# A change to a kernel

A Trainium2 kernel in raw Bass. Each change is traced through the code before it is run; then its result is given, and at the end why.

## The inputs

The reference program's inputs, by name, type and shape:

~~~text
x: float32 [32, 128, 128]
ctx_2048: float32 [32, 128, 256]
L0_attn_attn_mask: int32 [2, 256]
L0_attn_W_q: float32 [16, 128, 64]
L0_attn_W_k: float32 [16, 128, 64]
L0_attn_W_v: float32 [16, 128, 64]
L0_attn_W_o: float32 [16, 64, 128]
L0_attn_b_q: float32 [16, 64]
L0_attn_b_k: float32 [16, 64]
L0_attn_b_v: float32 [16, 64]
L0_attn_b_o: float32 [128]
L0_attn_ln_w: float32 [128]
L0_attn_ln_b: float32 [128]
L0_xattn_w_qkv: float32 [384, 128]
L0_xattn_w_proj: float32 [128, 128]
L0_xattn_b_proj: float32 [128]
L0_ffn_gate_w: float32 [8, 128]
L0_ffn_gate_proj_w: float32 [8, 256, 128]
L0_ffn_up_proj_w: float32 [8, 256, 128]
L0_ffn_down_proj_w: float32 [8, 128, 256]
~~~

## The kernel

This version passes the check below. Parts that the changes do not touch are left out, as marked.

~~~python
from contextlib import ExitStack
import concourse.bass as bass
from concourse import mybir
F32 = mybir.dt.float32
BF16 = mybir.dt.bfloat16
F16 = mybir.dt.float16
I32 = mybir.dt.int32
ALU = mybir.AluOpType
ACT = mybir.ActivationFunctionType
AX_X = mybir.AxisListType.X
P = 128
NB = 32
D = 128
H = 16
E1 = 64
PAIRS = H // 2
G1 = 4
HPG = H // G1
E2 = D // H
HALVES = 2
UNITS = 4
ROWS = 32
SHIFT = 16.0
X2_SCALE = 16.0
W2_SCALE = 16.0
QKV_SCALE = X2_SCALE * W2_SCALE
KEYS2 = 2 * P
NE = 8
HID = 256
HT = HID // P
TOPK = 2
TOKENS = NB * P
CAPACITY = int(1.25 * TOKENS / NE)
CB = 4
NC = NB // CB
LISTS = TOPK * NE
LT = CAPACITY // P
SLOTS = LISTS * CAPACITY
ROW = D + 2
NOWHERE = 1 << 20
CHUNKS = ((0, 3), (3, 2))
UNITS_OF_ROWS = LISTS * len(CHUNKS)
YB = 5
ROUTED = ((0, 6), (6, 6), (12, 6), (18, 6), (24, 4), (28, 2), (30, 1), (31, 1))
RANKS = 3 * P + NE
EPS = 1e-5
X1_SCALE = 16.0
NORM_SCALE = 256.0
W_SCALE = 256.0
H_SCALE = 16.0
Z_SCALE = 4.0
MASKED = -3.0e38
def weight_banks(e):
    return ((0, 1), (2, 3), (4, 5), (0, 1))[e] if e < 4 else (5, 5)
def routed(b, lag):
    return [(t, b0, n) for t, (b0, n) in enumerate(ROUTED) if b == b0 + n + 2 + lag]
def scattered(b, g):
    return [(t, b0 + q // 2, q % 2) for t, (b0, n) in enumerate(ROUTED)
            for q in (4 * (b - b0 - n - 5) + g,) if 0 <= q < 2 * n]
def unit_of(n):
    l, c = divmod(n, len(CHUNKS))
    first, tiles = CHUNKS[c]
    return l, c, l % NE, l // NE, first, tiles
def rows_sent(n):
    return 16 * sum(unit_of(m)[5] for m in range(n % YB, n + 1, YB))
def peel(body, b, steps):
    body(b, b % 2, lambda k: 0 <= b + k < NB, steps)
def run_batches(eng, first, last, body, steps, after={}):
    for b in range(first, 3):
        peel(body, b, steps)
        if b in after:
            after[b]()
    for b in range(3, last):
        peel(body, b, steps)
def run_joined(self_attention, cross_attention):
    for b, ahead in ((NB - 2, -2), (NB - 1, -1)):
        for g in range(G1):
            peel(self_attention, b, (g,))
            peel(cross_attention, ahead, (g,))
    peel(self_attention, NB, range(G1))
def unit_heads(u):
    return [(t, l) for t in (2 * (u // 2), 2 * (u // 2) + 1) for l in (2 * (u % 2), 2 * (u % 2) + 1)]
def back(b, parity, g, k, n):
    off, unit = divmod(g - k, n)
    return off, unit, (parity + off) % 2
def build(nc, x, ctx, W_q, W_k, W_v, W_o, b_q, b_k, b_v, b_o, ln_w, ln_b, w_qkv, w_proj, b_proj,
          gate_w, gate_proj_w, up_proj_w, down_proj_w, out):
    es = ExitStack()
    with es:
        def sb(name, shape, dt=F32):
            return es.enter_context(nc.sbuf_tensor(name, shape, dt))
        def sem(name):
            return es.enter_context(nc.semaphore(name))
        es.enter_context(nc.allow_non_contiguous_dma(reason="small weights and biases, loaded once"))
        x_all = sb("x_all", [P, NB, D])
# ... lines 96 to 133 left out
        running = sb("running", [P, 2, LISTS])
        limit = sb("limit", [P, LISTS])
        blank = sb("blank", [P, ROW], I32)
        rev_i = sb("rev_i", [P, NE], I32)
        rev = sb("rev", [P, NE])
        raw_s = sb("raw_s", [P, 5, P])
        raw_gu = sb("raw_gu", [P, 2 * NE * HT, P])
# ... lines 141 to 198 left out
        slot_ids = sb("slot_ids", [P, LISTS, LT], I32)
        slot_weights = sb("slot_weights", [P, LISTS, LT])
        idle = sb("idle", [P, 1])
        rows_in = w1[:, :, :, :, :].rearrange("p a i h e -> p (a i h e)").bitcast(F32)[:, 0:3 * LT * ROW].rearrange(
            "p (a j w) -> p a j w", a=3, w=ROW)
# ... lines 204 to 207 left out
        h_hi, h_lo = hidden[:, 0, :, :, :], hidden[:, 1, :, :, :]
        y_sb = wo_all[:, :, :, :].rearrange("p a t q -> p (a t q)")[:, 0:YB * 3 * D].rearrange(
            "p (a j d) -> p a j d", a=YB, j=3)
        y_in = raw_gu
        bv_wide = probsT[:, 0:2, :].rearrange("p a q -> p (a q)")
        z_aug = zT[:, 0:4, :].rearrange("p t q -> p (t q)")
        raw_d = kT[:, :, :, :].rearrange("p a t q -> p (a t) q")
        ps = [es.enter_context(nc.psum_tensor(f"ps{i}", [P, 512], F32)) for i in range(8)]
        slots = nc.dram_tensor("slots", (SLOTS, ROW), F32).ap()
        y_part = [nc.dram_tensor(f"y_part{k}", (TOKENS, D), F32).ap() for k in range(TOPK)]
        alone = sem("alone")
        const_filled = sem("const_filled"); const_ready = sem("const_ready"); masks_ready = sem("masks_ready")
        x_first_loaded = sem("x_first_loaded"); x_rest_loaded = sem("x_rest_loaded")
# ... lines 221 to 230 left out
        raw_experts_loaded = sem("raw_experts_loaded"); raw_s_transposed = sem("raw_s_transposed")
        raw_s_taken = sem("raw_s_taken"); weights_high = sem("weights_high")
        weights_transposed = sem("weights_transposed"); weights_split = sem("weights_split")
        blank_ready = sem("blank_ready"); slots_blank = sem("slots_blank"); y_zeroed = sem("y_zeroed")
        sa_stats = sem("sa_stats"); sa_mean_var = sem("sa_mean_var"); sa_var_eps = sem("sa_var_eps")
        sa_rstd = sem("sa_rstd")
        sa_bias_added = sem("sa_bias_added"); sa_norm = sem("sa_norm")
# ... lines 238 to 274 left out
        hidden_ready = sem("hidden_ready"); hidden_high = sem("hidden_high"); hidden_split = sem("hidden_split")
        expert_output = sem("expert_output"); y_ready = sem("y_ready")
        y_sent = [sem(f"y_sent{i}") for i in range(YB)]
        y_loaded = [sem(f"y_loaded{i}") for i in range(NC)]; y_added = sem("y_added")
        stored = sem("stored")
        block = es.enter_context(nc.Block())
        out_r = out.rearrange("b t d -> t b d")
        def bcast(ap, n):
            return ap.unsqueeze(2).to_broadcast([ap.shape[0], ap.shape[1], n])
        @block.sync
        def _(sp):
            xr = x.rearrange("b t d -> t b d")
            sp.dma_start(x_all[:, 0:4, :], xr[:, 0:4, :]).then_inc(x_first_loaded, 16)
            for dst, src, loaded in ((wq, W_q, qkv_loaded[0]), (wk, W_k, qkv_loaded[1]), (wv, W_v, qkv_loaded[2])):
                sp.dma_start(dst[:, :, :], src.rearrange("h d e -> d h e")).then_inc(loaded, 16)
            for a in range(2):
                wo_r = W_o.rearrange("(t a) e d -> a e t d", a=2)
                sp.dma_start(wo[64 * a:64 * a + 64, :, :], wo_r[a]).then_inc(wo_loaded, 16)
            sp.dma_start(raw_s[:, 0:3, :], w_qkv.rearrange("(c p) d -> p c d", p=P)).then_inc(raw_s_loaded, 16)
            sp.dma_start(raw_s[:, 3, :], w_proj).then_inc(raw_s_loaded, 16)
            sp.dma_start(raw_s[0:NE, 4, :], gate_w).then_inc(raw_s_loaded, 16)
            sp.dma_start(x_all[:, 4:NB, :], xr[:, 4:NB, :]).then_inc(x_rest_loaded, 16)
            sp.wait_ge(blank_ready, 3)
            sp.dma_start(slots.rearrange("(p j) w -> p j w", p=P),
                         blank[:, :].bitcast(F32).unsqueeze(1).to_broadcast([P, SLOTS // P, ROW])).then_inc(slots_blank, 16)
            for k in range(TOPK):
                sp.dma_start(y_part[k].rearrange("(p j) d -> p j d", p=P),
                             blank[:, 0:D].bitcast(F32).unsqueeze(1).to_broadcast([P, NB, D])).then_inc(y_zeroed, 16)
            def context(b, parity, valid, steps):
                if valid(1):
                    n, np_ = b + 1, (parity + 1) % 2
                    if valid(0):
                        sp.wait_ge(context_loaded, 16 * n)
                    if valid(-1):
                        sp.wait_ge(ca_context_keys, n - 1)
                        sp.wait_ge(ca_context_values, n - 1)
                    sp.dma_start(ctx_row[:, np_, :], ctx[n, :, :]).then_inc(context_loaded, 16)
            run_batches(sp, -1, NB - 1, context, None)
            sp.wait_ge(sa_z_in_bank, HALVES * NB)
            tiles = NE * HT
            sp.dma_start(raw_gu[:, 0:tiles, :],
                         gate_proj_w.rearrange("e (c p) d -> p (e c) d", p=P)).then_inc(raw_experts_loaded, 16)
            sp.dma_start(raw_gu[:, tiles:2 * tiles, :],
                         up_proj_w.rearrange("e (c p) d -> p (e c) d", p=P)).then_inc(raw_experts_loaded, 16)
            sp.dma_start(raw_d.rearrange("p (e c) h -> p e (c h)", c=HT),
                         down_proj_w.rearrange("e d h -> d e h")).then_inc(raw_experts_loaded, 16)
            def wait_sent(last):
                for n in range(max(0, last - YB + 1), last + 1):
                    sp.wait_ge(y_sent[n % YB], rows_sent(n))
            def load_output(k):
                yr = y_part[k].rearrange("(b p) d -> p b d", p=P)
                for c in range(NC):
                    if k > 0:
                        sp.wait_ge(y_added, c + 1)
                    sp.dma_start(y_in[:, CB * c:CB * c + CB, :], yr[:, CB * c:CB * c + CB, :]).then_inc(y_loaded[c], 16)
            sp.wait_ge(rows_scattered, 16 * NB * TOPK)
            for l in range(LISTS):
                if l >= 3:
                    sp.wait_ge(xg_in_bank, 2 * (l - 3) + 2)
                    sp.wait_ge(meta_taken, 2 * (l - 3) + 2)
                if l == NE + 5:
                    wait_sent(2 * NE - 1)
                    load_output(0)
                own = slots[l * CAPACITY:(l + 1) * CAPACITY, :].rearrange("(p j) w -> p j w", p=P)
                sp.dma_start(rows_in[:, l % 3, :, :], own).then_inc(rows_loaded[l % 3], 16)
            wait_sent(UNITS_OF_ROWS - 1)
            load_output(1)
            for c in range(NC):
                sp.wait_ge(y_added, NC + c + 1)
                sp.dma_start(out_r[:, CB * c:CB * c + CB, :], x_all[:, CB * c:CB * c + CB, :]).then_inc(stored, 16)
            sp.wait_ge(stored, 16 * NC)
        @block.gpsimd
        def _(pool):
# ... lines 348 to 354 left out
            nc.gpsimd.affine_select(out=ident[:, :], in_=ident[:, :], compare_op=ALU.not_equal, fill=1.0,
                                    base=0, pattern=[[-1, P]], channel_multiplier=1).then_inc(const_ready, 1)
            nc.gpsimd.affine_select(out=causal[:, :, :], in_=causal[:, :, :], compare_op=ALU.is_ge,
                                    fill=MASKED, base=0, pattern=[[0, HPG], [-1, P]],
                                    channel_multiplier=1).then_inc(const_ready, 1)
            nc.gpsimd.affine_select(out=hmask[:, :, :], in_=hmask[:, :, :], compare_op=ALU.is_ge, fill=0.0, base=0,
                                    pattern=[[-32, 4], [-E2, 4]], channel_multiplier=1).then_inc(const_ready, 1)
            nc.gpsimd.iota(rev_i[:, :], pattern=[[-1, NE]], base=NE, channel_multiplier=0).then_inc(const_ready, 1)
            nc.gpsimd.affine_select(out=upto[:, :], in_=upto[:, :], compare_op=ALU.is_ge, fill=0.0, base=0,
                                    pattern=[[1, P]], channel_multiplier=-1).then_inc(const_ready, 1)
            pool.wait_ge(const_ready, 5)
            nc.gpsimd.tensor_copy(rev[:, :], rev_i[:, :]).then_inc(const_ready, 1)
            nc.gpsimd.affine_select(out=hmask[:, :, :], in_=hmask[:, :, :], compare_op=ALU.is_ge, fill=0.0, base=E2 - 1,
                                    pattern=[[32, 4], [E2, 4]], channel_multiplier=-1).then_inc(const_ready, 1)
            nc.gpsimd.tensor_copy(ident_b[:, :], ident[:, :]).then_inc(const_ready, 1)
            nc.gpsimd.tensor_copy(ident_h[:, :], ident[:, :]).then_inc(const_ready, 1)
            def self_attention(b, parity, valid, steps):
                for g in steps:
# ... lines 373 to 387 left out
                    if valid(2):
                        n = b + 2
                        if g == 0:
                            pool.wait_ge(sa_mean_var, n + 1)
                            pool.sem_inc(alone)
                            nc.gpsimd.tensor_scalar(ve[:, 0:1], mv[:, 0, 1:2], 1.0 + EPS, EPS ** 2,
                                                    ALU.mult, ALU.add).then_inc(sa_var_eps, 1)
                            pool.wait_ge(sa_var_eps, n + 1)
                            nc.gpsimd.tensor_tensor(rstd[:, 0:1], ve[:, 0:1], neg_half[:, :],
                                                    ALU.pow).then_inc(sa_rstd, 1)
                    if valid(0) and g == 3:
                        if not valid(-1):
                            pool.wait_ge(bo_ready, 1)
                        pool.wait_ge(sa_norm, b + 1)
                        nc.gpsimd.tensor_tensor(x_all[:, b, :], x_all[:, b, :], bo[:, :], ALU.add).then_inc(sa_bias_added, 1)
            def cross_attention(b, parity, valid, steps):
                for g in steps:
# ... lines 405 to 413 left out
                    if g == 1 and valid(-3):
# ... lines 415 to 417 left out
                        nc.gpsimd.tensor_scalar(ve[:, 3:4], mv[:, 3, 1:2], EPS, NORM_SCALE ** -2,
                                                ALU.add, ALU.mult).then_inc(ff_var_eps, 1)
                        pool.wait_ge(ff_var_eps, n + 1)
                        nc.gpsimd.tensor_tensor(rstd[:, 3:4], ve[:, 3:4], neg_half[:, :], ALU.pow).then_inc(ff_rstd, 1)
# ... lines 422 to 427 left out
                    if g == 2 and valid(2):
                        n = b + 2
                        pool.wait_ge(ca_mean_var, n + 1)
                        pool.sem_inc(alone)
                        nc.gpsimd.tensor_scalar(ve[:, 2:3], mv[:, 2, 1:2], EPS, None, ALU.add).then_inc(ca_var_eps, 1)
                        pool.wait_ge(ca_var_eps, n + 1)
                        nc.gpsimd.tensor_tensor(rstd[:, 2:3], ve[:, 2:3], neg_half[:, :], ALU.pow).then_inc(ca_rstd, 1)
# ... lines 435 to 459 left out
                    if g == 3 and valid(2):
                        n = b + 2
                        pool.wait_ge(ca_norm, n + 1)
                        nc.gpsimd.tensor_tensor(x_all[:, n, :], x_all[:, n, :], bp[:, :], ALU.add).then_inc(ca_bias_added, 1)
                    for t, m, k in scattered(b, g):
                        pool.wait_ge(slots_ready, t + 1)
                        pool.wait_ge(row_weights_ready, t + 1)
                        pool.wait_ge(ff_x_split, m + 1)
                        pool.wait_ge(slots_blank, 16)
                        nc.gpsimd.indirect_dma_start(slots, bass.IndirectOffsetOnAxis(ap=slot[:, m, k:k + 1], axis=0),
                                                     rows[:, m, k:k + ROW], None, bounds_check=SLOTS - 1,
                                                     oob_is_err=False).then_inc(rows_scattered, 16)
            def prepare():
                nc.gpsimd.memset(va[:, :, :, :, :], 0.0).then_inc(values_zeroed, 1)
                nc.gpsimd.memset(keys4[:, :, :, :], SHIFT)
                nc.gpsimd.memset(padded[:, :, :, :], 0.0)
                nc.gpsimd.memset(blank[:, 0:D], 0).then_inc(blank_ready, 1)
                nc.gpsimd.memset(blank[:, D:ROW], NOWHERE).then_inc(blank_ready, 1)
                nc.gpsimd.iota(row_ids, pattern=[[P, NB]], base=0, channel_multiplier=1).then_inc(blank_ready, 1)
                nc.gpsimd.iota(base_i[:, :], pattern=[[CAPACITY, LISTS]], base=-1, channel_multiplier=0).then_inc(blank_ready, 1)
                pool.wait_ge(blank_ready, 4)
                nc.gpsimd.tensor_copy(running[:, 0, :], base_i[:, :]).then_inc(blank_ready, 1)
                pool.wait_ge(blank_ready, 5)
                nc.gpsimd.tensor_scalar(limit[:, :], running[:, 0, :], float(CAPACITY), None, ALU.add).then_inc(blank_ready, 1)
                pool.wait_ge(values_zeroed, 1)
                nc.gpsimd.memset(va[:, :, :, :, E2:E2 + 1], 1.0).then_inc(values_zeroed, 1)
                pool.wait_ge(values_zeroed, 2)
                pool.wait_ge(row_biases_loaded, 32)
            run_batches(pool, -2, NB - 2, self_attention, range(G1), {-2: prepare})
            run_joined(self_attention, cross_attention)
            run_batches(pool, 0, NB + 6, cross_attention, range(UNITS))
            pool.wait_ge(y_zeroed, 16 * TOPK)
            def keep_meta(l):
                k = l // NE
                pool.wait_ge(rows_loaded[l % 3], 16 * (l // 3 + 1))
                nc.gpsimd.tensor_copy(slot_ids[:, l, :], rows_in[:, l % 3, :, ROW - 1 - k].bitcast(I32)).then_inc(meta_taken, 1)
                nc.gpsimd.tensor_copy(slot_weights[:, l, :], rows_in[:, l % 3, :, k * (ROW - 1)]).then_inc(meta_taken, 1)
            for l in range(3):
                keep_meta(l)
            for n in range(UNITS_OF_ROWS):
                l, c, e, k, first, tiles = unit_of(n)
                pool.wait_ge(meta_taken, 2 * l + 2)
                pool.wait_ge(y_ready, n + 1)
                for j in range(tiles):
                    nc.gpsimd.indirect_dma_start(y_part[k], bass.IndirectOffsetOnAxis(ap=slot_ids[:, l, first + j:first + j + 1], axis=0),
                                                 y_sb[:, n % YB, j, :], None, bounds_check=TOKENS - 1,
                                                 oob_is_err=False).then_inc(y_sent[n % YB], 16)
                if c == 0 and l + 3 < LISTS:
                    keep_meta(l + 3)
        @block.scalar
        def _(act):
            act.dma_start(raw_ln[0:1, :], ln_w.rearrange("(o n) -> o n", o=1)).then_inc(ln_loaded, 16)
            act.dma_start(raw_ln[1:2, :], ln_b.rearrange("(o n) -> o n", o=1)).then_inc(ln_loaded, 16)
            for i, src in enumerate((b_q, b_k, b_v)):
                act.dma_start(raw_b[:, i, :], src.rearrange("(t a) e -> t (a e)", a=2)).then_inc(biases_loaded, 16)
            act.dma_start(bo[:, :], b_o.rearrange("(o n) -> o n", o=1).to_broadcast([P, D])).then_inc(row_biases_loaded, 16)
            act.dma_start(bp[:, :], b_proj.rearrange("(o n) -> o n", o=1).to_broadcast([P, D])).then_inc(row_biases_loaded, 16)
            for i, w in enumerate((wq, wk, wv)):
                act.wait_ge(qkv_loaded[i], 16)
# ... lines 519 to 522 left out
                def copy_transposed(g):
                    off, u, _ = back(b, parity, g, 2, G1)
                    if valid(off):
                        act.wait_ge(sa_pT_in_bank, G1 * (b + off) + u + 1)
                        nc.scalar.copy(probsT[:, u, :], ps[6][:, :]).then_inc(sa_pT_taken, 1)
                def exponentials(u):
                    if valid(0):
                        act.wait_ge(sa_max, G1 * b + u + 1)
                        for i in range(HPG):
                            last = nc.scalar.activation(probs[:, u, i * P:(i + 1) * P],
                                                        ps[u][:, i * P:(i + 1) * P], ACT.Exp,
                                                        bias=nmax[:, u, i:i + 1])
                        last.then_inc(sa_exp, 1)
# ... lines 536 to 612 left out
            def take_weights(e, part):
                bank = ps[weight_banks(e)[part]]
                tiles = (slice(0, 2 * HT), slice(2 * HT, 3 * HT))[part]
                act.wait_ge(weights_transposed, 2 * e + part + 1)
                nc.scalar.activation(w_hi[:, e, tiles, :], bank[:, 0:(tiles.stop - tiles.start) * P], ACT.Copy,
                                     scale=W_SCALE).then_inc(weights_high, 1)
# ... lines 619 to 628 left out
            def take_rows(l):
                act.wait_ge(xg_in_bank, 2 * l + 1)
                first, tiles = CHUNKS[0]
                nc.scalar.copy(xg[:, l % 2, :, 0:tiles * P], ps[4][:, 0:tiles * P].bitcast(F16).rearrange(
                    "p (a q) -> p a q", a=2)).then_inc(xg_taken, 1)
# ... lines 634 to 652 left out
        def _(dve):
            dve.wait_ge(ln_transposed, 1)
            nc.vector.tensor_scalar(lnwb[:, :], ps[1][:, 0:2], X1_SCALE, None, ALU.mult).then_inc(ln_ready, 1)
            dve.wait_ge(ln_ready, 1)
            def self_attention(b, parity, valid, steps):
                def maximum(u):
                    if valid(0):
                        dve.wait_ge(sa_scores, HALVES * b + u // 2 + 1)
                        nc.vector.reduce_max(nmax[:, u, :], ps[u][:, :].rearrange("p (h k) -> p h k", h=HPG),
                                             AX_X, negate=True).then_inc(sa_max, 1)
                def sums(off, u):
                    if valid(off):
                        t = G1 * (b + off) + u
                        dve.wait_ge(sa_exp, t + 1)
                        nc.vector.reduce_sum(rsum[:, u, :], probs[:, u, :].rearrange("p (h k) -> p h k", h=HPG),
                                             AX_X).then_inc(sa_sums, 1)
                        dve.wait_ge(sa_sums, t + 1)
                        nc.vector.reciprocal(rinv[:, u, :], rsum[:, u, :]).then_inc(sa_inverse_sums, 1)
                for g in steps:
                    if g == 3 and valid(2):
# ... lines 673 to 675 left out
                        nc.vector.tensor_scalar(xT[:, :], ps[7][:, 0:P], lnwb[:, 0:1], lnwb[:, 1:2],
                                                ALU.mult, ALU.add).then_inc(sa_xT_taken, 1)
                    if g == 0:
                        maximum(0)
# ... lines 680 to 731 left out
            def prepare():
                dve.wait_ge(biases_transposed, 1)
                nc.vector.tensor_scalar(bq[:, :], ps[1][:, 0:PAIRS], E1 ** -0.5, None, ALU.mult)
                nc.vector.tensor_copy(bk[:, :], ps[1][:, PAIRS:2 * PAIRS])
                nc.vector.tensor_copy(bv[:, :], ps[1][:, 2 * PAIRS:3 * PAIRS]).then_inc(biases_ready, 1)
                dve.wait_ge(biases_ready, 1)
                for i, w in enumerate((wq, wk, wv)):
                    dve.wait_ge(w1_high_ready, i + 1)
                    nc.vector.scalar_tensor_tensor(out=w1_lo[:, i, :, :], in0=w[:, :, :], scalar=W_SCALE,
                                                   in1=w1_hi[:, i, :, :], op0=ALU.mult,
                                                   op1=ALU.subtract).then_inc(w1_low_ready, 1)
            def prepare_cross():
# ... lines 744 to 776 left out
                nc.vector.tensor_scalar(low_k[:, :], jmask[:, 1:2], -1.0 / QKV_SCALE, None, ALU.mult)
                nc.vector.tensor_scalar(k_bias[:, :], jmask[:, 3:4], SHIFT, None, ALU.mult).then_inc(masks_ready, 1)
                dve.wait_ge(masks_ready, 2)
                dve.wait_ge(values_zeroed, 2)
            def pack(dst, part, bank):
                return nc.vector.scalar_tensor_tensor(out=dst, in0=bank, scalar=1.0 / QKV_SCALE, in1=part,
                                                      op0=ALU.mult, op1=ALU.add)
            r_count = [0]
            def then(ins):
                r_count[0] += 1
                ins.then_inc(routing_step, 1)
                dve.wait_ge(routing_step, r_count[0])
            def shift(t, b0, n):
                own = slice(b0, b0 + n)
                then(nc.vector.reduce_max(rt_a[:, 0:n], logits[:, own, :], AX_X))
                nc.vector.tensor_tensor(gates[:, 0:n, :], logits[:, own, :], bcast(rt_a[:, 0:n], NE),
                                        ALU.subtract).then_inc(logits_shifted, 1)
# ... lines 794 to 811 left out
            def weigh(t, b0, n):
                own, a, r = slice(b0, b0 + n), pair_sum[:, 0:n], pair_inv[:, 0:n]
                then(nc.vector.tensor_tensor(a, topw[:, own, 0], topw[:, own, 1], ALU.add))
                then(nc.vector.scalar_tensor_tensor(out=a, in0=total[:, own], scalar=1e-9, in1=a, op0=ALU.mult, op1=ALU.add))
                dve.wait_ge(chosen_ready, t + 1)
                then(nc.vector.reciprocal(r, a))
                for k, column in enumerate((0, ROW)):
                    last = nc.vector.scalar_tensor_tensor(out=rows[:, own, column], in0=topw[:, own, k],
                                                          scalar=1.0 / (H_SCALE * W_SCALE), in1=r, op0=ALU.mult, op1=ALU.mult)
                last.then_inc(row_weights_ready, 1)
            def place(t, b0, n):
# ... lines 823 to 827 left out
                else:
                    dve.wait_ge(blank_ready, 6)
                bank = ps[7][:, RANKS:RANKS + (n + 1) * LISTS].rearrange("p (b c) -> p b c", c=LISTS)
                then(nc.vector.tensor_tensor(rk, bank[:, 0:n, :], now.unsqueeze(1).to_broadcast([P, n, LISTS]), ALU.add))
                nc.vector.tensor_tensor(after, bank[:, n, :], now, ALU.add).then_inc(ranks_taken, 1)
                then(nc.vector.tensor_tensor(ov, rk, limit[:, :].unsqueeze(1).to_broadcast([P, n, LISTS]), ALU.is_gt))
                then(nc.vector.scalar_tensor_tensor(out=ov, in0=ov, scalar=float(NOWHERE), in1=rk, op0=ALU.mult, op1=ALU.add))
# ... lines 835 to 837 left out
            def cross_attention(b, parity, valid, steps):
                near = 6 if valid(0) else 4
                for g in steps:
# ... lines 841 to 881 left out
                    if g == 0 and valid(-3):
# ... lines 883 to 885 left out
                        nc.vector.tensor_tensor(x_all[:, n, :], ps[7][:, P:2 * P], x_all[:, n, :],
                                                ALU.add).then_inc(ca_residual, 1)
                        dve.wait_ge(ca_residual, n + 1)
                        dve.sem_inc(alone)
                        nc.vector.bn_stats(bst[:, 3, :], x_all[:, n, :]).then_inc(ff_stats, 1)
                        dve.wait_ge(ff_stats, n + 1)
                        dve.sem_inc(alone)
                        nc.vector.bn_aggr(mv[:, 3, :], bst[:, 3, :]).then_inc(ff_mean_var, 1)
                    if g == 0 and valid(2):
                        n = b + 2
                        dve.sem_inc(alone)
                        nc.vector.bn_stats(bst[:, 2, :], x_all[:, n, :]).then_inc(ca_stats, 1)
                        dve.wait_ge(ca_stats, n + 1)
                        dve.sem_inc(alone)
# ... lines 900 to 931 left out
            def split_weights(e, part):
                bank = ps[weight_banks(e)[part]]
                tiles = (slice(0, 2 * HT), slice(2 * HT, 3 * HT))[part]
                dve.wait_ge(weights_high, 2 * e + part + 1)
                nc.vector.scalar_tensor_tensor(out=w_lo[:, e, tiles, :],
                                               in0=bank[:, 0:(tiles.stop - tiles.start) * P].rearrange("p (c q) -> p c q", q=P),
                                               scalar=W_SCALE, in1=w_hi[:, e, tiles, :], op0=ALU.mult,
                                               op1=ALU.subtract).then_inc(weights_split, 1)
            def take_rows(l):
                dve.wait_ge(xg_in_bank, 2 * l + 2)
                first, tiles = CHUNKS[1]
                nc.vector.tensor_copy(xg[:, l % 2, :, first * P:CAPACITY], ps[4][:, 0:tiles * P].bitcast(F16).rearrange(
                    "p (a q) -> p a q", a=2)).then_inc(xg_taken, 1)
            def weigh_output(n):
                l, c, e, k, first, tiles = unit_of(n)
                dve.wait_ge(expert_output, n + 1)
                if n >= YB:
                    dve.wait_ge(y_sent[n % YB], rows_sent(n - YB))
                dve.wait_ge(meta_taken, 2 * l + 2)
                weight = slot_weights[:, l, first:first + tiles]
                nc.vector.tensor_tensor(y_sb[:, n % YB, 0:tiles, :],
                                        ps[6 + c][:, 0:tiles * D].rearrange("p (j d) -> p j d", d=D),
                                        bcast(weight, D), ALU.mult).then_inc(y_ready, 1)
            def add_output(k, c):
                own = slice(CB * c, CB * c + CB)
                dve.wait_ge(y_loaded[c], 16 * (k + 1))
                nc.vector.tensor_tensor(x_all[:, own, :], x_all[:, own, :], y_in[:, own, :], ALU.add).then_inc(y_added, 1)
            for e in range(4):
                split_weights(e, 0)
                split_weights(e, 1)
            take_rows(0)
            for n in range(UNITS_OF_ROWS):
                l, c, e, k, first, tiles = unit_of(n)
                width = tiles * P
                for i in range(HT):
# ... lines 967 to 978 left out
                dve.wait_ge(hidden_high, n + 1)
                nc.vector.tensor_tensor(h_lo[:, n % 4, :, 0:width], hT[:, n % 2, :, 0:width], h_hi[:, n % 4, :, 0:width],
                                        ALU.subtract).then_inc(hidden_split, 1)
                if 0 <= n - 2 * NE - 7 < NC:
                    add_output(0, n - 2 * NE - 7)
            weigh_output(UNITS_OF_ROWS - 2)
            weigh_output(UNITS_OF_ROWS - 1)
            for c in range(NC):
                if c > 0:
                    dve.wait_ge(y_added, NC + c)
                else:
                    dve.wait_ge(y_added, NC)
                add_output(1, c)
        @block.tensor
        def _(pe):
            def mm(o, l, r, start=True, stop=True, **kw):
                return nc.tensor.matmul(o, l, r, start=start, stop=stop, **kw)
            def self_attention(b, parity, valid, steps):
                for g in steps:
# ... lines 998 to 1045 left out
                    if g == 3 and valid(-1):
# ... lines 1047 to 1052 left out
                        if not valid(1):
                            pe.wait_ge(ca_xT_taken, 1 if valid(0) else 2)
                        for i in range(PAIRS):
                            for k, (z, w) in enumerate(((zT_hi, wo_hi), (zT_hi, wo_lo), (zT_lo, wo_hi))):
# ... lines 1057 to 1084 left out
            def prepare():
                pe.wait_ge(biases_loaded, 48)
                pe.wait_ge(ln_ready, 1)
                for i in range(3):
                    last = nc.tensor.transpose(ps[1][:, PAIRS * i:PAIRS * (i + 1)], raw_b[:, i, :],
                                               ident[0:PAIRS, 0:PAIRS])
                last.then_inc(biases_transposed, 1)
            def prepare_cross():
                pe.wait_ge(raw_s_loaded, 16 * 3)
                for i in range(4):
                    last = nc.tensor.transpose(ps[3][:, i * P:(i + 1) * P], raw_s[:, i, :], ident[:, :])
                last.then_inc(raw_s_transposed, 1)
                nc.tensor.transpose(ps[6][:, P:P + NE], raw_s[0:NE, 4, :], ident[0:NE, 0:NE]).then_inc(raw_s_transposed, 1)
                pe.wait_ge(bv_wide_ready, 1)
                pe.wait_ge(wo_loaded, 32)
                for i in range(PAIRS):
                    last = mm(ps[6][:, 0:P], bv_wide[:, i * P:(i + 1) * P], wo[:, i, :], i == 0, i == PAIRS - 1)
                last.then_inc(bv_wo_summed, 1)
# ... lines 1103 to 1133 left out
            def scores(b, g):
                if g == 0:
                    pe.wait_ge(ca_keys_taken, b + 1)
                    pe.wait_ge(ca_k_packed, b + 1)
                    pe.wait_ge(ca_q_packed, b + 1)
                if g > 0 or b > 0:
                    pe.wait_ge(ca_max, UNITS * b + g)
                for i, (t, l) in enumerate(unit_heads(g)):
                    r = slice(ROWS * l, ROWS * l + ROWS)
                    last = mm(ps[i % 2][:, (i // 2) * KEYS2:(i // 2 + 1) * KEYS2], q_part[r, b % 2, t, :],
                              kT2[r, b % 3, t, :])
                last.then_inc(ca_scores, 1)
# ... lines 1146 to 1159 left out
            def transpose_weights(e, part):
                bank = ps[weight_banks(e)[part]]
                if e >= 3:
                    pe.wait_ge(weights_split, 2 if e == 3 else 2 * e + part)
                if part == 0:
                    for i in range(HT):
# ... lines 1166 to 1172 left out
            def cross_attention(b, parity, valid, steps):
                n = b + 1
                near = 6 if valid(0) else 4
                for g in steps:
# ... lines 1177 to 1232 left out
                    if g == 2 and valid(-3):
                        pe.wait_ge(ff_norm, b - 2)
                        pe.wait_ge(ca_residual, b - 2)
                        nc.tensor.transpose(ps[7][:, 2 * P:3 * P], xn3[:, :], ident[:, :]).then_inc(ff_xT_in_bank, 1)
                    if g == 3 and valid(1):
# ... lines 1238 to 1287 left out
            def transpose_rows(l, c):
                first, tiles = CHUNKS[c]
                bank = ps[4][:, 0:tiles * P].bitcast(F16)
                pe.wait_ge(rows_loaded[l % 3], 16 * (l // 3 + 1))
                if 2 * l + c > 0:
                    pe.wait_ge(xg_taken, 2 * l + c)
# ... lines 1294 to 1302 left out
            def down(n):
                l, c, e, k, first, tiles = unit_of(n)
                pe.wait_ge(hidden_split, n + 1)
                if n >= 2:
                    pe.wait_ge(y_ready, n - 1)
                for j in range(tiles):
                    for i in range(HT):
                        own = slice(j * P, (j + 1) * P)
                        for r, (h, v) in enumerate(((h_hi, w_hi), (h_hi, w_lo), (h_lo, w_hi))):
                            last = mm(ps[6 + c][:, own], h[:, n % 4, i, own], v[:, e, 2 * HT + i, :],
                                      i == 0 and r == 0, i == HT - 1 and r == 2)
                last.then_inc(expert_output, 1)
            transpose_rows(0, 0)
            transpose_rows(0, 1)
            for n in range(UNITS_OF_ROWS):
# ... lines 1318 to 1321 left out
                if k == 0:
                    pe.wait_ge(weights_split, max(2 * e + 2, 8))
                for i in range(HT):
                    if n > 0:
# ... lines 1326 to 1341 left out
_INS = ["x", "ctx_2048", "L0_attn_W_q", "L0_attn_W_k", "L0_attn_W_v", "L0_attn_W_o", "L0_attn_b_q", "L0_attn_b_k",
        "L0_attn_b_v", "L0_attn_b_o", "L0_attn_ln_w", "L0_attn_ln_b", "L0_xattn_w_qkv", "L0_xattn_w_proj",
        "L0_xattn_b_proj", "L0_ffn_gate_w", "L0_ffn_gate_proj_w", "L0_ffn_up_proj_w", "L0_ffn_down_proj_w"]
def kernel(**inputs):
# ... lines 1346 to 1349 left out
    arrays, args = {}, []
    for name in _INS:
        a = np.ascontiguousarray(inputs[name])
        arrays[f"in_{name}"] = a
        args.append(nc.dram_tensor(f"in_{name}", a.shape, mybir.dt.from_np(a.dtype), kind="ExternalInput").ap())
    args.append(nc.dram_tensor("out_x", (NB, P, D), F32, kind="ExternalOutput").ap())
    build(nc, *args)
    return run_bass_kernel_spmd(nc, [arrays], core_ids=[0]).results[0]["out_x"]
~~~

## The check

Each version is built for the chip and then run in the instruction-level simulator with its race detector on. The run must end, and the outputs must be finite and agree with the reference within bounds. A version can fail by a data race, a semaphore race, a deadlock, NaN or inf, wrong values, a read of memory that it has not written, or a refusal by the build. The simulator fills memory that was never written with NaN and refuses most reads of bytes that still belong to an earlier tile. The race detector takes semaphore waits and drains, with what follows from them, as order. Queue order serves between TensorE's matmuls and transposes, except in the row-tile case below; on another engine it does not order a compute instruction's write after an earlier compute instruction's read, whatever the distance. It also counts as data races, when nothing orders them, two engines on one PSUM bank and 32-partition quadrant, reads included; two matmuls from different row tiles of one tiling mode into one bank and quadrant; and two Pool instructions in which different Q7 cores both read or both write the same 16 partitions, the cores being counted from each operand's start partition. A wait on an engine's compute instruction covers its earlier compute instructions. Most reads of SBUF or PSUM bytes last written under another tensor's name are refused, padding included.

## Change 1, to the kernel above

~~~diff
--- before.py
+++ after.py
@@ -134,6 +134,7 @@
         running = sb("running", [P, 2, LISTS])
         limit = sb("limit", [P, LISTS])
         blank = sb("blank", [P, ROW], I32)
+        spare_ids = sb("spare_ids", [P, SLOTS // P, 2], I32)
         rev_i = sb("rev_i", [P, NE], I32)
         rev = sb("rev", [P, NE])
         raw_s = sb("raw_s", [P, 5, P])
@@ -208,13 +209,12 @@
         h_hi, h_lo = hidden[:, 0, :, :, :], hidden[:, 1, :, :, :]
         y_sb = wo_all[:, :, :, :].rearrange("p a t q -> p (a t q)")[:, 0:YB * 3 * D].rearrange(
             "p (a j d) -> p a j d", a=YB, j=3)
-        y_in = raw_gu
         bv_wide = probsT[:, 0:2, :].rearrange("p a q -> p (a q)")
         z_aug = zT[:, 0:4, :].rearrange("p t q -> p (t q)")
         raw_d = kT[:, :, :, :].rearrange("p a t q -> p (a t) q")
         ps = [es.enter_context(nc.psum_tensor(f"ps{i}", [P, 512], F32)) for i in range(8)]
         slots = nc.dram_tensor("slots", (SLOTS, ROW), F32).ap()
-        y_part = [nc.dram_tensor(f"y_part{k}", (TOKENS, D), F32).ap() for k in range(TOPK)]
+        out_rows = out.rearrange("b t d -> (b t) d")
         alone = sem("alone")
         const_filled = sem("const_filled"); const_ready = sem("const_ready"); masks_ready = sem("masks_ready")
         x_first_loaded = sem("x_first_loaded"); x_rest_loaded = sem("x_rest_loaded")
@@ -231,7 +231,7 @@
         raw_experts_loaded = sem("raw_experts_loaded"); raw_s_transposed = sem("raw_s_transposed")
         raw_s_taken = sem("raw_s_taken"); weights_high = sem("weights_high")
         weights_transposed = sem("weights_transposed"); weights_split = sem("weights_split")
-        blank_ready = sem("blank_ready"); slots_blank = sem("slots_blank"); y_zeroed = sem("y_zeroed")
+        blank_ready = sem("blank_ready"); slots_blank = sem("slots_blank")
         sa_stats = sem("sa_stats"); sa_mean_var = sem("sa_mean_var"); sa_var_eps = sem("sa_var_eps")
         sa_rstd = sem("sa_rstd")
         sa_bias_added = sem("sa_bias_added"); sa_norm = sem("sa_norm")
@@ -275,10 +275,9 @@
         hidden_ready = sem("hidden_ready"); hidden_high = sem("hidden_high"); hidden_split = sem("hidden_split")
         expert_output = sem("expert_output"); y_ready = sem("y_ready")
         y_sent = [sem(f"y_sent{i}") for i in range(YB)]
-        y_loaded = [sem(f"y_loaded{i}") for i in range(NC)]; y_added = sem("y_added")
         stored = sem("stored")
         block = es.enter_context(nc.Block())
-        out_r = out.rearrange("b t d -> t b d")
+        out_r = out[0:NB, :, :].rearrange("b t d -> t b d")
         def bcast(ap, n):
             return ap.unsqueeze(2).to_broadcast([ap.shape[0], ap.shape[1], n])
         @block.sync
@@ -297,9 +296,11 @@
             sp.wait_ge(blank_ready, 3)
             sp.dma_start(slots.rearrange("(p j) w -> p j w", p=P),
                          blank[:, :].bitcast(F32).unsqueeze(1).to_broadcast([P, SLOTS // P, ROW])).then_inc(slots_blank, 16)
-            for k in range(TOPK):
-                sp.dma_start(y_part[k].rearrange("(p j) d -> p j d", p=P),
-                             blank[:, 0:D].bitcast(F32).unsqueeze(1).to_broadcast([P, NB, D])).then_inc(y_zeroed, 16)
+            sp.wait_ge(slots_blank, 16)
+            sp.dma_start(slots.rearrange("(p j) w -> p j w", p=P)[:, :, D:ROW], spare_ids[:, :, :].bitcast(F32)).then_inc(slots_blank, 16)
+            def store(c):
+                sp.wait_ge(ca_residual, CB * c + CB)
+                sp.dma_start(out_r[:, CB * c:CB * c + CB, :], x_all[:, CB * c:CB * c + CB, :]).then_inc(stored, 16)
             def context(b, parity, valid, steps):
                 if valid(1):
                     n, np_ = b + 1, (parity + 1) % 2
@@ -309,6 +310,8 @@
                         sp.wait_ge(ca_context_keys, n - 1)
                         sp.wait_ge(ca_context_values, n - 1)
                     sp.dma_start(ctx_row[:, np_, :], ctx[n, :, :]).then_inc(context_loaded, 16)
+                if b >= 8 and b % CB == 0:
+                    store((b - 8) // CB)
             run_batches(sp, -1, NB - 1, context, None)
             sp.wait_ge(sa_z_in_bank, HALVES * NB)
             tiles = NE * HT
@@ -318,30 +321,15 @@
                          up_proj_w.rearrange("e (c p) d -> p (e c) d", p=P)).then_inc(raw_experts_loaded, 16)
             sp.dma_start(raw_d.rearrange("p (e c) h -> p e (c h)", c=HT),
                          down_proj_w.rearrange("e d h -> d e h")).then_inc(raw_experts_loaded, 16)
-            def wait_sent(last):
-                for n in range(max(0, last - YB + 1), last + 1):
-                    sp.wait_ge(y_sent[n % YB], rows_sent(n))
-            def load_output(k):
-                yr = y_part[k].rearrange("(b p) d -> p b d", p=P)
-                for c in range(NC):
-                    if k > 0:
-                        sp.wait_ge(y_added, c + 1)
-                    sp.dma_start(y_in[:, CB * c:CB * c + CB, :], yr[:, CB * c:CB * c + CB, :]).then_inc(y_loaded[c], 16)
+            for c in range((NB - 10) // CB + 1, NC):
+                store(c)
             sp.wait_ge(rows_scattered, 16 * NB * TOPK)
             for l in range(LISTS):
                 if l >= 3:
                     sp.wait_ge(xg_in_bank, 2 * (l - 3) + 2)
                     sp.wait_ge(meta_taken, 2 * (l - 3) + 2)
-                if l == NE + 5:
-                    wait_sent(2 * NE - 1)
-                    load_output(0)
                 own = slots[l * CAPACITY:(l + 1) * CAPACITY, :].rearrange("(p j) w -> p j w", p=P)
                 sp.dma_start(rows_in[:, l % 3, :, :], own).then_inc(rows_loaded[l % 3], 16)
-            wait_sent(UNITS_OF_ROWS - 1)
-            load_output(1)
-            for c in range(NC):
-                sp.wait_ge(y_added, NC + c + 1)
-                sp.dma_start(out_r[:, CB * c:CB * c + CB, :], x_all[:, CB * c:CB * c + CB, :]).then_inc(stored, 16)
             sp.wait_ge(stored, 16 * NC)
         @block.gpsimd
         def _(pool):
@@ -465,7 +453,7 @@
                         pool.wait_ge(slots_ready, t + 1)
                         pool.wait_ge(row_weights_ready, t + 1)
                         pool.wait_ge(ff_x_split, m + 1)
-                        pool.wait_ge(slots_blank, 16)
+                        pool.wait_ge(slots_blank, 16 * 2)
                         nc.gpsimd.indirect_dma_start(slots, bass.IndirectOffsetOnAxis(ap=slot[:, m, k:k + 1], axis=0),
                                                      rows[:, m, k:k + ROW], None, bounds_check=SLOTS - 1,
                                                      oob_is_err=False).then_inc(rows_scattered, 16)
@@ -473,8 +461,9 @@
                 nc.gpsimd.memset(va[:, :, :, :, :], 0.0).then_inc(values_zeroed, 1)
                 nc.gpsimd.memset(keys4[:, :, :, :], SHIFT)
                 nc.gpsimd.memset(padded[:, :, :, :], 0.0)
-                nc.gpsimd.memset(blank[:, 0:D], 0).then_inc(blank_ready, 1)
-                nc.gpsimd.memset(blank[:, D:ROW], NOWHERE).then_inc(blank_ready, 1)
+                nc.gpsimd.memset(blank[:, :], 0).then_inc(blank_ready, 1)
+                nc.gpsimd.iota(spare_ids[:, :, :], pattern=[[1, SLOTS // P], [0, 2]], base=TOKENS,
+                               channel_multiplier=SLOTS // P).then_inc(blank_ready, 1)
                 nc.gpsimd.iota(row_ids, pattern=[[P, NB]], base=0, channel_multiplier=1).then_inc(blank_ready, 1)
                 nc.gpsimd.iota(base_i[:, :], pattern=[[CAPACITY, LISTS]], base=-1, channel_multiplier=0).then_inc(blank_ready, 1)
                 pool.wait_ge(blank_ready, 4)
@@ -488,24 +477,21 @@
             run_batches(pool, -2, NB - 2, self_attention, range(G1), {-2: prepare})
             run_joined(self_attention, cross_attention)
             run_batches(pool, 0, NB + 6, cross_attention, range(UNITS))
-            pool.wait_ge(y_zeroed, 16 * TOPK)
-            def keep_meta(l):
-                k = l // NE
-                pool.wait_ge(rows_loaded[l % 3], 16 * (l // 3 + 1))
-                nc.gpsimd.tensor_copy(slot_ids[:, l, :], rows_in[:, l % 3, :, ROW - 1 - k].bitcast(I32)).then_inc(meta_taken, 1)
-                nc.gpsimd.tensor_copy(slot_weights[:, l, :], rows_in[:, l % 3, :, k * (ROW - 1)]).then_inc(meta_taken, 1)
-            for l in range(3):
-                keep_meta(l)
+            def all_sent(last):
+                for n in range(last - YB + 1, last + 1):
+                    pool.wait_ge(y_sent[n % YB], rows_sent(n))
+            pool.wait_ge(stored, 16 * NC)
             for n in range(UNITS_OF_ROWS):
                 l, c, e, k, first, tiles = unit_of(n)
+                if n == UNITS_OF_ROWS // TOPK:
+                    all_sent(n - 1)
                 pool.wait_ge(meta_taken, 2 * l + 2)
                 pool.wait_ge(y_ready, n + 1)
                 for j in range(tiles):
-                    nc.gpsimd.indirect_dma_start(y_part[k], bass.IndirectOffsetOnAxis(ap=slot_ids[:, l, first + j:first + j + 1], axis=0),
-                                                 y_sb[:, n % YB, j, :], None, bounds_check=TOKENS - 1,
-                                                 oob_is_err=False).then_inc(y_sent[n % YB], 16)
-                if c == 0 and l + 3 < LISTS:
-                    keep_meta(l + 3)
+                    nc.gpsimd.indirect_dma_start(out_rows, bass.IndirectOffsetOnAxis(ap=slot_ids[:, l, first + j:first + j + 1], axis=0),
+                                                 y_sb[:, n % YB, j, :], None, bounds_check=TOKENS + SLOTS - 1,
+                                                 compute_op=ALU.add).then_inc(y_sent[n % YB], 16)
+            all_sent(UNITS_OF_ROWS - 1)
         @block.scalar
         def _(act):
             act.dma_start(raw_ln[0:1, :], ln_w.rearrange("(o n) -> o n", o=1)).then_inc(ln_loaded, 16)
@@ -942,6 +928,11 @@
                 first, tiles = CHUNKS[1]
                 nc.vector.tensor_copy(xg[:, l % 2, :, first * P:CAPACITY], ps[4][:, 0:tiles * P].bitcast(F16).rearrange(
                     "p (a q) -> p a q", a=2)).then_inc(xg_taken, 1)
+            def keep_meta(l):
+                k = l // NE
+                dve.wait_ge(rows_loaded[l % 3], 16 * (l // 3 + 1))
+                nc.vector.tensor_copy(slot_ids[:, l, :], rows_in[:, l % 3, :, ROW - 1 - k].bitcast(I32)).then_inc(meta_taken, 1)
+                nc.vector.tensor_copy(slot_weights[:, l, :], rows_in[:, l % 3, :, k * (ROW - 1)]).then_inc(meta_taken, 1)
             def weigh_output(n):
                 l, c, e, k, first, tiles = unit_of(n)
                 dve.wait_ge(expert_output, n + 1)
@@ -952,14 +943,12 @@
                 nc.vector.tensor_tensor(y_sb[:, n % YB, 0:tiles, :],
                                         ps[6 + c][:, 0:tiles * D].rearrange("p (j d) -> p j d", d=D),
                                         bcast(weight, D), ALU.mult).then_inc(y_ready, 1)
-            def add_output(k, c):
-                own = slice(CB * c, CB * c + CB)
-                dve.wait_ge(y_loaded[c], 16 * (k + 1))
-                nc.vector.tensor_tensor(x_all[:, own, :], x_all[:, own, :], y_in[:, own, :], ALU.add).then_inc(y_added, 1)
             for e in range(4):
                 split_weights(e, 0)
                 split_weights(e, 1)
             take_rows(0)
+            for l in range(3):
+                keep_meta(l)
             for n in range(UNITS_OF_ROWS):
                 l, c, e, k, first, tiles = unit_of(n)
                 width = tiles * P
@@ -979,16 +968,10 @@
                 dve.wait_ge(hidden_high, n + 1)
                 nc.vector.tensor_tensor(h_lo[:, n % 4, :, 0:width], hT[:, n % 2, :, 0:width], h_hi[:, n % 4, :, 0:width],
                                         ALU.subtract).then_inc(hidden_split, 1)
-                if 0 <= n - 2 * NE - 7 < NC:
-                    add_output(0, n - 2 * NE - 7)
+                if c == 1 and l + 3 < LISTS:
+                    keep_meta(l + 3)
             weigh_output(UNITS_OF_ROWS - 2)
             weigh_output(UNITS_OF_ROWS - 1)
-            for c in range(NC):
-                if c > 0:
-                    dve.wait_ge(y_added, NC + c)
-                else:
-                    dve.wait_ge(y_added, NC)
-                add_output(1, c)
         @block.tensor
         def _(pe):
             def mm(o, l, r, start=True, stop=True, **kw):
@@ -1352,6 +1335,6 @@
         a = np.ascontiguousarray(inputs[name])
         arrays[f"in_{name}"] = a
         args.append(nc.dram_tensor(f"in_{name}", a.shape, mybir.dt.from_np(a.dtype), kind="ExternalInput").ap())
-    args.append(nc.dram_tensor("out_x", (NB, P, D), F32, kind="ExternalOutput").ap())
+    args.append(nc.dram_tensor("out_x", (NB + SLOTS // P, P, D), F32, kind="ExternalOutput").ap())
     build(nc, *args)
-    return run_bass_kernel_spmd(nc, [arrays], core_ids=[0]).results[0]["out_x"]
+    return run_bass_kernel_spmd(nc, [arrays], core_ids=[0]).results[0]["out_x"][0:NB]
~~~

### Trace

1. Hunks, in order.
 - New SBUF `spare_ids` [128, 80, 2] I32, 640 B per partition.
 - `y_in` and `y_part` go; `out_rows` views `out` as rows.
 - Semaphores `y_zeroed`, `y_loaded`, `y_added` go. `out_r` covers `out[0:NB]`.
 - Sync: the `y_part` blanking goes; a second DMA writes columns D:ROW of `slots`; `store(c)` moves to the cross phase; the final loads and stores go.
 - Pool: scatters wait `slots_blank` 32; the blank memsets change; `keep_meta` leaves; scatters become `compute_op=ALU.add` into `out_rows`, with `all_sent` at n=16 and at the end.
 - Vector: `keep_meta` arrives, `add_output` goes.
 - `out_x` grows to NB + 80 blocks; the caller returns `[0:NB]`.

2. Constants. CAPACITY = int(1.25·4096/8) = 640, LISTS = 16, SLOTS = 10240, SLOTS//P = 80, UNITS_OF_ROWS = 32. `out` has (32+80)·128 = 14336 rows = TOKENS + SLOTS, so `bounds_check=TOKENS + SLOTS - 1` is its last row. The 640 B growth is small; the printed lines do not allow a total.

3. Blank counts. Does `sp.wait_ge(blank_ready, 3)` still cover both sources? Pool increments on the memset (1), the `spare_ids` iota (2), the `row_ids` iota (3) and the `base_i` iota (4), the same total as before. Value 3 covers `blank` and `spare_ids`, and later waits for 4 and 5 keep their meaning.

4. Slot ids. The iota gives 4096 + 80p + j. `slots.rearrange("(p j) w -> p j w", p=P)` puts row 80p + j there, so slot s holds 4096 + s twice. The second DMA follows `sp.wait_ge(slots_blank, 16)`, and the scatters wait for 32, the full total of both. That write after write is ordered. Its 8-byte runs make 10240 descriptors, 640 per engine over 16 engines, far below 65,535.

5. Can id bits do harm as data in an empty slot? For k=0 the row is weight at 0, features at 1..128, id at 129. Column 128 then holds 4096..9215 as bits, and as fp16 the low half is 0x1000..0x23FF, finite and below 0.5. The weight is 0. For k=1 the features 0..127 are zero, the id is column 128, and the weight column 129 holds a tiny subnormal. The products are finite.

6. Stores. `context` at b=8, 12, ..., 28 stores c=0..5; `range((32-10)//4+1, 8)` gives c=6 and 7. All eight are issued once, so `stored` reaches 128. For c=0, `store` waits `ca_residual` 4, which Vector's cross iteration 6 (n = b−3 = 3) supplies.
 Could that block a context load which iteration 6 needs? At b=8 ctx[9] has already been issued. The cross iterations begin at −2, so the first context is handled at most two iterations ahead, and iteration 6 needs at most ctx[8]. The middle trip b=20 stores c=3, needing 16 residuals and iteration 18; ctx[21] is already issued. No cycle there.
 `x_all[:, n, :]` has no later printed writer: Pool's bias addition precedes that block's residual, and `add_output` is gone.

7. Metadata on Vector. `keep_meta(0..2)` needs loads which Sync issues without a ring wait. At n=1, `keep_meta(3)` waits for the load of list 3, which needs `xg_in_bank` 2 and `meta_taken` 2; list 0 has already supplied both. At n=17 (l=8), list 11 needs `xg_in_bank` 18 and `meta_taken` 18, both from list 8. At n=25 (l=12), the last call takes list 15. Writes go to distinct `slot_ids[:, l, :]`. Integer copies are exact for ids below 2^24. Sync reuses a `rows_in` slot only after `meta_taken`, and Pool waits `meta_taken, 2 * l + 2` before using the offsets. The added reads are ordered.

8. Reuse of `y_sb`. Vector writes unit n after `y_sent[n % YB]` reaches `rows_sent(n - YB)`, unchanged. At n=16 Pool waits units 11..15, one per semaphore, each at the cumulative total, so every k=0 scatter has landed. These transfers need nothing issued after the wait, so it cannot lock up. The final `all_sent(31)` covers 27..31.

9. Do accumulates overlap? The Trainium skill, on DMA, warns that an accumulating transfer reads its destination and writes later with nothing holding the bytes, and that an index repeated in one DMA loses additions. A token has one first choice, hence one slot in lists 0..7, and one second choice in lists 8..15. The n=16 wait separates them. Empty slots have separate spare rows. Token rows are fully written before accumulation by `pool.wait_ge(stored, 16 * NC)`. The token part is sound. The operation is on GpSimd, the engine that the skill allows for accumulate, and it is fp32 to fp32.

10. Who writes the spare rows before an accumulate reads them? `store` writes only `out_r`, taken from `out[0:NB, :, :]`, hence rows 0..4095. The second blanking DMA writes `slots`, not `out`. The former zero fills were of `y_part`, and they were removed. No printed line initializes rows 4096..14335 of `out`.

11. Are those rows reached? At most 4096·2 = 8192 token copies enter 10240 slots, so at least 2048 slots stay blank on every input. A blank slot keeps id 4096 + s. This is within the new bounds, so its row is no longer dropped as NOWHERE was. The DMA reads `out` row 4096 + s, adds a zero or finite product, and writes it back. Under the check's NaN fill, the old value is NaN, and NaN + 0 stays NaN in `out_x`. The `[0:NB]` slice hides this from the returned array but not from the DMA itself, nor from a check of the whole output tensor. Spare rows of filled slots are never written either.

12. Could that still be harmless? Only if external outputs start as zeros; no printed line establishes this.

13. Weighing. The orders around `slots`, `rows_in`, `y_sb`, and the two top-k passes close. The remaining fault is certain on every schedule: read-modify-write of uninitialized spare output rows. The likely first sign is NaN in the accumulate's destination, with an explicit unwritten-read refusal as the near alternative. Failure is forecast, with real uncertainty over how external outputs start.

Verdict before the run: it produces NaN or inf (chance of passing: 42 in 100).

### Result

The version passed the check. It also gave the right result on a Trainium2 chip.

## Why change 1 passed

A near version failed with a semaphore race:

~~~text
SemaphoreRace: Pool (I-2543) waits for semaphore $240 stored >= 128, which can be met by SP (I-219) (incremented it to 112), SP (I-221) (incremented it to 128) and also by SP (I-223) (incremented it to 144), SP (I-225) (incremented it to 160): on hardware the wait may pass after either.
~~~

From that version to this one (the hunks that bear on the fault; 6 others are left out):

~~~diff
--- before.py
+++ after.py
@@ -320,5 +322,5 @@
             sp.dma_start(raw_d.rearrange("p (e c) h -> p e (c h)", c=HT),
                          down_proj_w.rearrange("e d h -> d e h")).then_inc(raw_experts_loaded, 16)
-            for c in range((NB - 9) // CB - 1, NC):
+            for c in range((NB - 10) // CB + 1, NC):
                 store(c)
             sp.wait_ge(rows_scattered, 16 * NB * TOPK)
~~~

The tight spot is `pool.wait_ge(stored, 16 * NC)`, which must mean that every plain store into `out` has landed before accumulates touch the same rows. `context` stores c = 0 to 5 (b = 8, 12, ..., 28). The tail `range((NB - 10) // CB + 1, NC)` starts at 22 // 4 + 1 = 6 and adds 6 and 7: eight stores, total 128, so 128 is the full count.

In the near version `(NB - 9) // CB - 1` is 23 // 4 - 1 = 4. Chunks 4 and 5 were stored twice: ten stores, total 160. The message's four increments, 112, 128, 144 and 160, fit the tail's c = 4, 5, 6, 7. Pool could pass at 128 while stores of c = 6 and 7 were in flight, and such a write can erase an addition.

The deciding rule is in the message; the Trainium skill on DMA supports it: later DMAs' early engine increments can fill a count, and a plain write landing inside an accumulate is lost.

Across the two passes, `all_sent(n - 1)` orders second choices after first ones. `spare_ids` gives each blank slot its own row.

The trace in hindsight. Steps 11 and 13 went wrong. "Under the check's NaN fill, the old value is NaN" carried the rule for never-written memory over to the start content of an `ExternalOutput` tensor, and "certain on every schedule" made that a fault. Step 12 had already noted that this depends on the unknown start content; it should have lowered the claim, not left it standing. Its "Only if external outputs start as zeros" was itself too narrow: any finite start content would serve as well, and so would a check that looks only at the returned `[0:NB]`.

The facts of step 10 are right: no printed line fills rows 4096 to 14335, and the passing version still accumulates there. The code shows why their values cannot reach the result: ids from 4096 up name only spare rows, each blank slot has its own, no printed line reads them back, and `[0:NB]` drops them. Whether the simulator starts outputs at zero or ignores those rows, the run does not tell.

Step 6 counted the stores correctly (six plus two, 128), which closes the near version's fault, but the last step did not name it as the riskiest wait. Step 9's token order also holds.

To carry over. When stores are split between a loop and a tail and another engine waits for their total before accumulating into the same rows, count both ranges and check that the sum equals the awaited value exactly. Before calling an accumulate into unwritten scratch rows of an output fatal, check what the output starts with and whether those rows are ever used.
